# A change to a kernel

A Trainium2 kernel in Tile for eight cores. Each change is traced through the code before it is run; then its result is given, and at the end why.

## The reference

~~~python
import numpy as np
import jax
import jax.numpy as jnp
def _softmax(x, axis=-1):
    return jax.nn.softmax(x, axis=axis)
def _gelu(x):
    return jax.nn.gelu(x, approximate=True)
def _silu(x):
    return jax.nn.silu(x)
def _sigmoid(x):
    return jax.nn.sigmoid(x)
def _layernorm(x, axis=-1, eps=1e-05):
    m = jnp.mean(x, axis=axis, keepdims=True)
    v = jnp.var(x, axis=axis, keepdims=True)
    return (x - m) / jnp.sqrt(v + eps)
def _scatter_add(tgt, idx, src, axis=0):
    return tgt.at[idx].add(src)
def _segment_sum(src, seg, n):
    return jax.ops.segment_sum(src, seg, n)
kernel_name = 'mk_macaron_d1_jaxref_r4_72aa84'
def setup_float32(seed: int=0):
    np.random.seed(seed)
    _w = jnp.asarray
    def _L0_attn_setup():
        import jax, jax.numpy as jnp
        import numpy as np
        B, S, D = (2, 512, 512)
        N_HEADS, N_KV_HEADS = (16, 4)
        HEAD_DIM = D // N_HEADS
        def _apply_rope(xh, positions):
            Dh = xh.shape[-1]
            half = Dh // 2
            freqs = 1.0 / 10000.0 ** (jnp.arange(half, dtype=jnp.float32) / half)
            angles = positions[:, None].astype(jnp.float32) * freqs[None, :]
            cos, sin = (jnp.cos(angles), jnp.sin(angles))
            xp = xh.reshape(*xh.shape[:-1], half, 2)
            x0, x1 = (xp[..., 0], xp[..., 1])
            r0 = x0 * cos - x1 * sin
            r1 = x0 * sin + x1 * cos
            return jnp.stack([r0, r1], axis=-1).reshape(xh.shape)
        key = jax.random.key(0)
        ks = jax.random.split(key, 5)
        x = jax.random.normal(ks[0], (B, S, D), dtype=jnp.float32)
        W_q = jax.random.normal(ks[1], (D, D), dtype=jnp.float32) * 0.02
        W_k = jax.random.normal(ks[2], (D, N_KV_HEADS * HEAD_DIM), dtype=jnp.float32) * 0.02
        W_v = jax.random.normal(ks[3], (D, N_KV_HEADS * HEAD_DIM), dtype=jnp.float32) * 0.02
        W_o = jax.random.normal(ks[4], (D, D), dtype=jnp.float32) * 0.02
        return {'x': x, 'W_q': W_q, 'W_k': W_k, 'W_v': W_v, 'W_o': W_o}
    _L0_attn_in = _L0_attn_setup()
    def _L0_ffn_setup():
        import jax, jax.numpy as jnp
        import numpy as np
        def _sparsify_2to4(h):
            B, S, I = h.shape
            g = h.reshape(B, S, I // 4, 4)
            a = jnp.abs(g)
            _, idx = jax.lax.top_k(a, 2)
            pos = jnp.arange(4)
            mask = (pos == idx[..., 0:1]) | (pos == idx[..., 1:2])
            return (g * mask.astype(g.dtype)).reshape(B, S, I)
        key = jax.random.key(0)
        k1, k2, k3, k4 = jax.random.split(key, 4)
        B, S, H, I = (4, 512, 512, 2048)
        x = jax.random.normal(k1, (B, S, H), dtype=jnp.float32)
        w_gate = jax.random.normal(k2, (H, I), dtype=jnp.float32) / np.sqrt(H)
        w_up = jax.random.normal(k3, (H, I), dtype=jnp.float32) / np.sqrt(H)
        w_down = jax.random.normal(k4, (I, H), dtype=jnp.float32) / np.sqrt(I)
        return {'x': x, 'w_gate': w_gate, 'w_up': w_up, 'w_down': w_down}
    _L0_ffn_in = _L0_ffn_setup()
    _d = {'L0_attn_x': _L0_attn_in['x'], 'L0_attn_W_q': _L0_attn_in['W_q'], 'L0_attn_W_k': _L0_attn_in['W_k'], 'L0_attn_W_v': _L0_attn_in['W_v'], 'L0_attn_W_o': _L0_attn_in['W_o'], 'L0_ffn_w_gate': _L0_ffn_in['w_gate'], 'L0_ffn_w_up': _L0_ffn_in['w_up'], 'L0_ffn_w_down': _L0_ffn_in['w_down']}
    _x0 = _d['L0_attn_x']
    _d['L0_attn_x'] = jax.random.normal(jax.random.fold_in(jax.random.key(0), 1), (8, 512, 512), dtype=_x0.dtype)
    del _x0
    return _d
def reference_float32(L0_attn_x, L0_attn_W_q, L0_attn_W_k, L0_attn_W_v, L0_attn_W_o, L0_ffn_w_gate, L0_ffn_w_up, L0_ffn_w_down):
    def _L0_attn_ref(x, W_q, W_k, W_v, W_o):
        import jax, jax.numpy as jnp
        import numpy as np
        B, S, D = (2, 512, 512)
        N_HEADS, N_KV_HEADS = (16, 4)
        HEAD_DIM = D // N_HEADS
        def _apply_rope(xh, positions):
            Dh = xh.shape[-1]
            half = Dh // 2
            freqs = 1.0 / 10000.0 ** (jnp.arange(half, dtype=jnp.float32) / half)
            angles = positions[:, None].astype(jnp.float32) * freqs[None, :]
            cos, sin = (jnp.cos(angles), jnp.sin(angles))
            xp = xh.reshape(*xh.shape[:-1], half, 2)
            x0, x1 = (xp[..., 0], xp[..., 1])
            r0 = x0 * cos - x1 * sin
            r1 = x0 * sin + x1 * cos
            return jnp.stack([r0, r1], axis=-1).reshape(xh.shape)
        b, s, d = x.shape
        positions = jnp.arange(s)
        rep = N_HEADS // N_KV_HEADS
        Q = (x @ W_q).reshape(b, s, N_HEADS, HEAD_DIM).transpose(0, 2, 1, 3)
        K = (x @ W_k).reshape(b, s, N_KV_HEADS, HEAD_DIM).transpose(0, 2, 1, 3)
        V = (x @ W_v).reshape(b, s, N_KV_HEADS, HEAD_DIM).transpose(0, 2, 1, 3)
        Qr = _apply_rope(Q, positions)
        K_rep = jnp.tile(K, (1, rep, 1, 1))
        V_rep = jnp.tile(V, (1, rep, 1, 1))
        Kr = _apply_rope(K_rep, positions)
        scores = jnp.einsum('bhqd,bhkd->bhqk', Qr, Kr) / HEAD_DIM ** 0.5
        weights = jax.nn.softmax(scores, axis=-1)
        out = jnp.einsum('bhqk,bhkd->bhqd', weights, V_rep)
        out = out.transpose(0, 2, 1, 3).reshape(b, s, d)
        return out @ W_o
    def _L0_ffn_ref(x, w_gate, w_up, w_down):
        import jax, jax.numpy as jnp
        import numpy as np
        def _sparsify_2to4(h):
            B, S, I = h.shape
            g = h.reshape(B, S, I // 4, 4)
            a = jnp.abs(g)
            _, idx = jax.lax.top_k(a, 2)
            pos = jnp.arange(4)
            mask = (pos == idx[..., 0:1]) | (pos == idx[..., 1:2])
            return (g * mask.astype(g.dtype)).reshape(B, S, I)
        h = jax.nn.silu(jnp.einsum('bsh,hi->bsi', x, w_gate)) * jnp.einsum('bsh,hi->bsi', x, w_up)
        h_sparse = _sparsify_2to4(h)
        return jnp.einsum('bsi,ih->bsh', h_sparse, w_down)
    x = L0_attn_x
    x = x + 0.5 * _L0_ffn_ref(_layernorm(x, axis=-1), L0_ffn_w_gate, L0_ffn_w_up, L0_ffn_w_down)
    x = x + _L0_attn_ref(_layernorm(x, axis=-1), L0_attn_W_q, L0_attn_W_k, L0_attn_W_v, L0_attn_W_o)
    x = x + 0.5 * _L0_ffn_ref(_layernorm(x, axis=-1), L0_ffn_w_gate, L0_ffn_w_up, L0_ffn_w_down)
    return x
_drawn_inputs = setup_float32
def setup_float32(seed=0):
    import zlib
    import numpy as np
    out = dict(_drawn_inputs(seed))
    spreads = {}
    factors = {'L0_attn_W_q': 8.0, 'L0_attn_W_k': 8.0, 'L0_attn_W_v': 5.002, 'L0_attn_W_o': 5.093}
    for name, (base, spread) in spreads.items():
        noise = np.random.default_rng([zlib.crc32(name.encode()), seed]).standard_normal(out[name].shape)
        drawn = base * np.exp(spread * noise) if base else spread * noise
        out[name] = jnp.asarray(drawn.astype(out[name].dtype))
    for name, factor in factors.items():
        out[name] = (out[name] * factor).astype(out[name].dtype)
    return out
def setup_inputs():
    return {k: jnp.asarray(v).astype(jnp.bfloat16) for k, v in setup_float32(0).items()}
def reference(**inputs):
    out = reference_float32(**{k: v.astype(jnp.float32) for k, v in inputs.items()})
    return jax.tree.map(lambda v: v.astype(jnp.bfloat16), out)
~~~

## The kernel

This version passes the check below.

~~~python
import numpy as np
import concourse.bass as bass
from concourse import mybir
BF = mybir.dt.bfloat16
F16 = mybir.dt.float16
F32 = mybir.dt.float32
I16 = mybir.dt.int16
U16 = mybir.dt.uint16
Alu = mybir.AluOpType
Act = mybir.ActivationFunctionType
AX = mybir.AxisListType.X
D, S, I = 512, 512, 2048
EPS = 1e-5
def input_shard_spec():
    return {"L0_attn_x": (("core_a", "core_b", "hbm"), None, None)}
def _tables():
    half = 16
    freqs = 1.0 / 10000.0 ** (np.arange(half, dtype=np.float32) / half)
    ang = np.arange(S, dtype=np.float32)[:, None] * freqs[None, :]
    cos, sin = np.cos(ang).astype(np.float32), np.sin(ang).astype(np.float32)
    c = np.zeros((32, S), np.float32)
    s = np.zeros((32, S), np.float32)
    c[0::2], c[1::2] = cos.T, cos.T
    s[0::2], s[1::2] = -sin.T, sin.T
    swap = np.zeros((128, 128), np.float32)
    for i in range(128):
        swap[i, i ^ 1] = 1.0
    r = np.float32(32.0 ** -0.25)
    return np.tile(c, (4, 1)) * r, np.tile(s, (4, 1)) * r, swap, np.eye(128, dtype=np.float32)
def kernel(tc, ins, outs):
    nc = tc.nc
    x_in = ins["L0_attn_x"]
    out = outs[0]
    V, A, G, PE = nc.vector, nc.scalar, nc.gpsimd, nc.tensor
    const = tc.sbuf_pool(name="const", bufs=1)
    work = tc.sbuf_pool(name="work", bufs=2)
    psum = tc.psum_pool(name="psum", bufs=1)
    with const as cp, work as wp, psum as pp:
        head = tc.manual_schedule()
        head.__enter__()
        xb = [cp.tile([128, D], BF, name=f"xb{t}") for t in range(4)]
        xr = x_in[0].rearrange("(t p) d -> t p d", p=128)
        ctab, stab, swapm, eye = _tables()
        ident = cp.tile([128, 128], F16, name="ident")
        swp = cp.tile([128, 128], F16, name="swp")
        cos_t = cp.tile([128, S], F16, name="cos_t")
        sin_t = cp.tile([128, S], F16, name="sin_t")
        wg = [cp.tile([128, 4, 512], BF, name=f"wg{b}") for b in range(4)]
        wu = [cp.tile([128, 4, 512], BF, name=f"wu{b}") for b in range(4)]
        wd = [cp.tile([128, 4, 512], BF, name=f"wd{b}") for b in range(4)]
        wq = cp.tile([128, 4, 512], BF, name="wq")
        wk = cp.tile([128, 4, 128], BF, name="wk")
        wv = cp.tile([128, 4, 128], BF, name="wv")
        wo = cp.tile([128, 4, 512], BF, name="wo")
        gr = ins["L0_ffn_w_gate"].rearrange("(k p) i -> p k i", p=128)
        ur = ins["L0_ffn_w_up"].rearrange("(k p) i -> p k i", p=128)
        dr = ins["L0_ffn_w_down"].rearrange("(b p j) h -> b p j h", p=128, j=4)
        def ld_g(e, b):
            e.dma_start(out=wg[b][:], in_=gr[:, :, b * 512:(b + 1) * 512])
        def ld_u(e, b):
            e.dma_start(out=wu[b][:], in_=ur[:, :, b * 512:(b + 1) * 512])
        def ld_d(e, b):
            e.dma_start(out=wd[b][:], in_=dr[b])
        def ld_w(e, dst, name):
            e.dma_start(out=dst[:], in_=ins[name].rearrange("(k p) i -> p k i", p=128))
        sy, sc = nc.sync, nc.scalar
        sy.dma_start(out=xb[0][:], in_=xr[0])
        sc.dma_start(out=xb[1][:], in_=xr[1])
        G.dma_start(out=ident[:], in_=nc.inline_tensor(eye, name="eye_c")[:, :])
        ld_g(sy, 0)
        ld_u(sc, 0)
        sy.dma_start(out=xb[2][:], in_=xr[2])
        sy.dma_start(out=xb[3][:], in_=xr[3])
        ld_g(sy, 1)
        ld_u(sy, 1)
        ld_d(sy, 0)
        ld_g(sy, 2)
        ld_u(sy, 2)
        ld_d(sy, 1)
        ld_g(sy, 3)
        ld_u(sy, 3)
        ld_d(sy, 2)
        ld_d(sy, 3)
        ld_w(sy, wk, "L0_attn_W_k")
        ld_w(sy, wq, "L0_attn_W_q")
        ld_w(sy, wv, "L0_attn_W_v")
        ld_w(sy, wo, "L0_attn_W_o")
        G.dma_start(out=swp[:], in_=nc.inline_tensor(swapm, name="swap_c")[:, :])
        G.dma_start(out=cos_t[:], in_=nc.inline_tensor(ctab, name="cos_c")[:, :])
        G.dma_start(out=sin_t[:], in_=nc.inline_tensor(stab, name="sin_c")[:, :])
        two_eye = cp.tile([128, 128], BF, name="two_eye")
        G.dma_start(out=two_eye[:], in_=nc.inline_tensor(2.0 * eye, name="eye2_c")[:, :])
        nhalf = cp.tile([128, 1], F32, name="nhalf")
        G.memset(nhalf[:], -0.5)
        warm = cp.tile([128, 1], F32, name="warm")
        A.activation(warm[:], nhalf[:], Act.Silu)
        vv = cp.tile([128, 4, 4, 33], F16, name="vv")
        turn = [0]
        def bank(tag="sa"):
            return pp.tile([128, 512], F32, name="sa", tag="sa", bufs=6)
        def bank2():
            turn[0] = (turn[0] + 1) % 3
            tag = "sb" if turn[0] == 0 else "sa"
            return [bank(tag), bank(tag)]
        def acc_tile(i, shape):
            return pp.tile(shape, F32, name=f"acc{i}", tag=f"acc{i}", bufs=1)
        def ln_stats(src):
            st = wp.tile([128, 6], F32, name="bnst", tag="bnst", bufs=3)
            V.bn_stats(st[:], src)
            return src, st
        def ln_rstd(sv, eps=EPS):
            src, st = sv
            mv = wp.tile([128, 2], F32, name="bnmv", tag="bnmv", bufs=3)
            rs = wp.tile([128, 2], F32, name="bnrs", tag="bnrs", bufs=3)
            V.bn_aggr(mv[:], st[:])
            V.tensor_scalar(rs[:, 0:1], mv[:, 1:2], eps, None, Alu.add)
            G.tensor_tensor(rs[:, 1:2], rs[:, 0:1], nhalf[:], Alu.pow)
            return src, mv, rs
        def ln_norm(sv):
            src, mv, rs = sv
            xn = wp.tile([128, D], F16, name="xn", tag="xn", bufs=3)
            V.tensor_scalar(xn[:], src, mv[:, 0:1], rs[:, 1:2], Alu.subtract, Alu.mult)
            return xn
        def ln_a(*srcs, eps=EPS):
            st = [ln_stats(x)[1] for x in srcs]
            mv = wp.tile([128, 2, 2], F32, name="bnmv2", tag="bnmv2", bufs=2)
            rs = wp.tile([128, 2, 2], F32, name="bnrs2", tag="bnrs2", bufs=2)
            for i in range(2):
                V.bn_aggr(mv[:, i, :], st[i][:])
            V.tensor_scalar(rs[:, 0, :], mv[:, :, 1], eps, None, Alu.add)
            G.tensor_tensor(rs[:, 1, :], rs[:, 0, :], nhalf[:].to_broadcast([128, 2]), Alu.pow)
            return [ln_norm((x, mv[:, i, :], rs[:, :, i])) for i, x in enumerate(srcs)]
        def t_tile(tag="sa"):
            return pp.tile([128, 4, 128], F16, name="tp", tag="sa" if tag == "sb" else tag, bufs=1 if tag == "acc0" else 6)
        def ln_b(xn, dstT, t, tag="sa"):
            tp = t_tile(tag)
            for k in range(4):
                PE.transpose(tp[:, k, :], xn[:, k * 128:(k + 1) * 128], ident[:])
            A.copy(dstT[:, :, t * 128:(t + 1) * 128], tp[:])
        class Ffn:
            def __init__(self, xT, c0, n, tanh=False):
                self.xT, self.c0, self.n, self.tanh = xT, c0, n, tanh
                self.s, self.hs = {}, {}
            def mm(self, ps, w, b, j0, js):
                n = self.n
                lw = w[b][:].rearrange("p k (c j) -> p k j c", j=4)
                for j in js:
                    for k in range(4):
                        PE.matmul(ps[:, j * n:(j + 1) * n], lhsT=lw[:, k, j0 + j, :],
                                  rhs=self.xT[:, k, self.c0:self.c0 + n], start=(k == 0), stop=(k == 3))
            def gu(self, b):
                n, J = self.n, 512 // self.n
                s16 = wp.tile([128, 4, n], F16, name="s16", tag="s16", bufs=3)
                u16 = wp.tile([128, 4, n], F16, name="u16", tag="u16", bufs=2)
                for j0 in range(0, 4, J):
                    gp, up = bank2()
                    self.mm(gp, wg, b, j0, range(J))
                    A.activation(s16[:, j0:j0 + J, :], gp[:].rearrange("p (j n) -> p j n", j=J), Act.Silu)
                    self.mm(up, wu, b, j0, range(J))
                    A.copy(u16[:, j0:j0 + J, :], up[:].rearrange("p (j n) -> p j n", j=J))
                self.s[b] = s16, u16
            def gu_steps(self, b):
                n = self.n
                if self.tanh:
                    if b % 2 == 0:
                        self.pair = wp.tile([128, 4, 2 * n], F16, name="s16", tag="s16", bufs=3)
                        self.s[b] = self.pair, None
                    s16 = self.pair[:, :, n * (b % 2):n * (b % 2 + 1)]
                    u16 = wp.tile([128, 4, n], F16, name="u16", tag="u16", bufs=2)
                else:
                    s16 = wp.tile([128, 4, n], F16, name="s16", tag="s16", bufs=3)
                    u16 = wp.tile([128, 4, n], F16, name="u16", tag="u16", bufs=2)
                    self.s[b] = s16, u16
                gp = bank("sb")
                gv = gp[:].rearrange("p (j n) -> p j n", j=4)
                self.mm(gp, wg, b, 0, (0, 1))
                yield 1
                self.mm(gp, wg, b, 0, (2, 3))
                if self.tanh:
                    t16 = wp.tile([128, 4, n], F16, name="t16", tag="t16", bufs=1)
                    g16 = wp.tile([128, 4, n], F16, name="g16", tag="g16", bufs=1)
                    self.t16 = t16
                    A.activation(t16[:], gv, Act.Tanh, scale=0.5)
                    A.copy(g16[:], gv)
                    V.tensor_scalar(t16[:], t16[:], 1.0, None, Alu.add)
                    G.tensor_tensor(t16[:], t16[:], g16[:], Alu.mult)
                else:
                    A.activation(s16[:], gv, Act.Silu)
                yield 1
                up = bank("sb")
                self.mm(up, wu, b, 0, (0, 1))
                yield 1
                self.mm(up, wu, b, 0, (2, 3))
                A.copy(u16[:], up[:].rearrange("p (j n) -> p j n", j=4))
                if self.tanh:
                    G.tensor_tensor(s16, t16[:], u16[:], Alu.mult)
                yield 1
            def sp(self, b, hmul=None):
                for _ in self.sp_steps(b, hmul):
                    pass
            def sp_steps(self, b, hmul=None):
                s16, u16 = self.s.pop(b)
                n = 2 * self.n if self.tanh else self.n
                if self.tanh:
                    h = s16
                else:
                    h = wp.tile([128, 4, n], F16, name="h", tag="h", bufs=2)
                    V.tensor_tensor(h[:], s16[:], u16[:], Alu.mult)
                ab = wp.tile([128, 7, n], F16, name="ab", tag="ab", bufs=2)
                if self.tanh:
                    yield 1
                V.tensor_single_scalar(ab[:, 0:4, :].bitcast(U16), h[:].bitcast(U16), 0x7FFF, Alu.bitwise_and)
                V.tensor_scalar(ab[:, 4:7, :].bitcast(I16), ab[:, 0:3, :].bitcast(I16), 1, None, Alu.add)
                yield 1
                mx = wp.tile([128, 2, 2, n], F16, name="mx", tag="mx", bufs=1)
                V.tensor_tensor(mx[:, 0], ab[:, 2:5:2, :], ab[:, 3:6:2, :], Alu.max)
                V.tensor_tensor(mx[:, 1], ab[:, 2:5:2, :], ab[:, 3:6:2, :], Alu.min)
                yield 1
                th = wp.tile([128, 2, 2, n], F16, name="th", tag="th", bufs=1)
                a0 = ab[:, 1:5, :]
                pr = bass.AP(a0.tensor, a0.offset, [list(a0.ap[0]), [2 * n, 2], [3 * n, 2], [1, n]])
                def bc(i):
                    return mx[:, i].unsqueeze(2).to_broadcast([128, 2, 2, n])
                V.tensor_tensor(th[:], pr, bc(0), Alu.min)
                yield 1
                V.tensor_tensor(th[:], th[:], bc(1), Alu.max)
                if self.tanh:
                    yield 1
                mk = wp.tile([128, 4, n], F16, name="mk", tag="mk", bufs=2)
                V.tensor_tensor(mk[:], ab[:, 0:4, :], th[:].rearrange("p a b n -> p (a b) n"), Alu.is_ge)
                hs = wp.tile([128, 4, n], F16, name="hs", tag="hs", bufs=4)
                if self.tanh:
                    for i in range(2):
                        c = slice(i * self.n, i * self.n + self.n)
                        G.tensor_tensor(hs[:, :, c], mk[:, :, c], h[:, :, c], Alu.mult)
                        self.hs[b + i] = hs[:, :, c]
                else:
                    (hmul or G).tensor_tensor(hs[:], mk[:], h[:], Alu.mult)
                    self.hs[b] = hs
                yield 1
            def dn(self, b, accs, res=None):
                hs = self.hs.pop(b)
                for tt, acc in enumerate(accs):
                    if b == 0 and res is not None:
                        PE.matmul(acc[:], lhsT=two_eye[:], rhs=res[tt][:], start=True, stop=False)
                    for j in range(4):
                        PE.matmul(acc[:], lhsT=hs[:, j, tt * 128:(tt + 1) * 128], rhs=wd[b][:, j, :],
                                  start=(b == 0 and j == 0 and res is None), stop=(b == 3 and j == 3))
        x1 = [cp.tile([128, D], F16, name=f"x1_{t}") for t in range(4)]
        x2 = [cp.tile([128, D], F32, name=f"x2_{t}") for t in range(4)]
        xT1 = cp.tile([128, 4, S], F16, name="xT1")
        xT2 = cp.tile([128, 4, S], F16, name="xT2")
        xT3 = xT1
        qT = [cp.tile([128, S], F16, name=f"qT{m}") for m in range(4)]
        kz = [cp.tile([128, S], F16, name=f"kz{g}") for g in range(4)]
        def proj_mm(lw, c0):
            ps = bank()
            for k in range(4):
                PE.matmul(ps[:, 0:256], lhsT=lw(k), rhs=xT2[:, k, c0:c0 + 256], start=(k == 0), stop=(k == 3))
            return ps
        def q_cp(ps, dst, c0):
            q16 = wp.tile([128, 256], F16, name="q16", tag="q16", bufs=8)
            A.copy(q16[:], ps[:, 0:256])
            return q16, dst, c0
        def rope_proj(dst, lw, c0):
            return q_cp(proj_mm(lw, c0), dst, c0)
        def q_mm(half, m):
            return proj_mm(lambda k: wq[:, k, m * 128:(m + 1) * 128], half * 256)
        def rope_fin(st):
            for _ in rope_steps(st):
                pass
        def rope_steps(st, dv=False):
            q16, dst, c0 = st
            n = 256
            ps = bank()
            PE.matmul(ps[:, 0:n], lhsT=swp[:], rhs=q16[:], start=True, stop=True)
            yield 1
            yield 1
            t1 = wp.tile([128, n], F16, name="t1", tag="t1", bufs=2)
            t2 = wp.tile([128, n], F16, name="t2", tag="t2", bufs=2)
            G.tensor_tensor(t1[:], q16[:], cos_t[:, c0:c0 + n], Alu.mult)
            if dst is None and c0 > 0:
                V.tensor_tensor(t2[:], ps[:, 0:n], sin_t[:, c0:c0 + n], Alu.mult)
                for g in range(4):
                    r = slice(32 * g, 32 * g + 32)
                    V.tensor_tensor(kz[g][r, c0:c0 + n], t1[r, :], t2[r, :], Alu.add)
                return
            if dv:
                V.tensor_tensor(t2[:], ps[:, 0:n], sin_t[:, c0:c0 + n], Alu.mult)
            else:
                A.copy(t2[:], ps[:, 0:n])
                G.tensor_tensor(t2[:], t2[:], sin_t[:, c0:c0 + n], Alu.mult)
            if dst is None:
                G.tensor_tensor(t2[:], t2[:], t1[:], Alu.add)
                for g in range(4):
                    r = slice(32 * g, 32 * g + 32)
                    A.copy(kz[g][r, c0:c0 + n], t2[r, :])
            else:
                G.tensor_tensor(dst[:, c0:c0 + n], t1[:], t2[:], Alu.add)
        def k_proj(half):
            return rope_proj(None, lambda k: wk[:, k, :], half * 256)
        def q_proj(half, m):
            return rope_proj(qT[m], lambda k: wq[:, k, m * 128:(m + 1) * 128], half * 256)
        def k_tile(t):
            ps = bank()
            for k in range(4):
                PE.matmul(ps[:, 0:128], lhsT=wk[:, k, :], rhs=xT2[:, k, t * 128:(t + 1) * 128], start=(k == 0), stop=(k == 3))
            q16 = wp.tile([128, 128], F16, name="k16", tag="k16", bufs=2)
            A.copy(q16[:], ps[:, 0:128])
            return q16, slice(t * 128, (t + 1) * 128)
        def k_fin(ks):
            t1 = wp.tile([128, 256], F16, name="kt1", tag="kt1", bufs=1)
            t2 = wp.tile([128, 256], F16, name="kt2", tag="kt2", bufs=1)
            for i, (q16, c) in enumerate(ks):
                ps = bank()
                PE.matmul(ps[:, 0:128], lhsT=swp[:], rhs=q16[:], start=True, stop=True)
                d = slice(128 * i, 128 * i + 128)
                V.tensor_tensor(t1[:, d], q16[:], cos_t[:, c], Alu.mult)
                V.tensor_tensor(t2[:, d], ps[:, 0:128], sin_t[:, c], Alu.mult)
            for g in range(4):
                r = slice(32 * g, 32 * g + 32)
                V.tensor_tensor(kz[g][r, 256:512], t1[r, :], t2[r, :], Alu.add)
        def v_proj(t):
            ps = bank()
            for k in range(4):
                PE.matmul(ps[:, 0:128], lhsT=xT2[:, k, t * 128:(t + 1) * 128], rhs=wv[:, k, :], start=(k == 0), stop=(k == 3))
            A.copy(vv[:, t, :, 0:32], ps[:, 0:128].rearrange("p (g d) -> p g d", g=4))
        def two():
            return [acc_tile(i, [128, 512]) for i in range(2)]
        def emit1(t0, acc):
            for i in range(2):
                V.scalar_tensor_tensor(x1[t0 + i][:], acc[i][:], 0.5, xb[t0 + i][:], Alu.mult, Alu.add)
            return ln_a(x1[t0][:], x1[t0 + 1][:])
        fa, fb = Ffn(xT1, 0, 256), Ffn(xT1, 256, 256)
        xn = ln_a(xb[0][:], xb[1][:])
        for t in range(2):
            ln_b(xn[t], xT1, t)
        fa.gu(0)
        xn = ln_a(xb[2][:], xb[3][:])
        for g in range(4):
            G.memset(kz[g][:], 0.0)
        G.memset(vv[:], 1.0)
        head.__exit__(None, None, None)
        fa.sp(0)
        for t in range(2):
            ln_b(xn[t], xT1, 2 + t)
        fa.gu(1)
        fa.sp(1)
        fa.gu(2)
        acc = two()
        fa.dn(0, acc)
        fa.sp(2)
        fa.gu(3)
        fa.dn(1, acc)
        fa.sp(3)
        fb.gu(0)
        fa.dn(2, acc)
        fb.sp(0)
        fb.gu(1)
        fa.dn(3, acc)
        xn = emit1(0, acc)
        fb.sp(1)
        fb.gu(2)
        acc = two()
        fb.dn(0, acc, xb[2:4])
        fb.sp(2)
        fb.gu(3)
        A.activation(warm[:], fb.s[3][0][:, 3, 255:256], Act.Exp)
        fb.dn(1, acc)
        for t in range(2):
            ln_b(xn[t], xT2, t)
        fb.sp(3, V)
        kp = k_proj(0)
        qp = [q_proj(0, m) for m in range(2)]
        fb.dn(2, acc)
        rope_fin(kp)
        v_proj(0)
        v_proj(1)
        with tc.manual_schedule(engines={mybir.EngineType.DVE, mybir.EngineType.Pool, mybir.EngineType.PE, mybir.EngineType.Activation}):
            fb.dn(3, acc)
            a0 = ln_rstd(ln_stats(acc[0][:]), 4.0 * EPS)
            a1 = ln_rstd(ln_stats(acc[1][:]), 4.0 * EPS)
            n0, n1 = ln_norm(a0), ln_norm(a1)
            qm = [q_mm(0, m) for m in (2, 3)]
            rope_fin(qp[0])
            qp += [q_cp(ps, qT[2 + i], 0) for i, ps in enumerate(qm)]
            ln_b(n0, xT2, 2)
            tp = t_tile()
            for k in range(4):
                PE.transpose(tp[:, k, :], n1[:, k * 128:(k + 1) * 128], ident[:])
            V.tensor_copy(xT2[:, :, 384:512], tp[:])
            A.activation(x1[2][:], acc[0][:], Act.Copy, scale=0.5)
            ks = [k_tile(2), k_tile(3)]
            A.activation(x1[3][:], acc[1][:], Act.Copy, scale=0.5)
            k_fin(ks)
            rope_fin(qp[1])
            v_proj(2)
            v_proj(3)
        pend, av, o16 = {}, {}, {}
        cur = {}
        AHEAD = 2
        PAIR = 32
        def s_mm(i):
            t, m, g = i // 16, i // 4 % 4, i % 4
            ps = bank()
            PE.matmul(ps[:], lhsT=qT[m][:, t * 128:(t + 1) * 128], rhs=kz[g][:], start=True, stop=True)
            cur[i] = ps
        def s_pair(i):
            t, m, g = i // 16, i // 4 % 4, i % 4
            pss = [bank(), bank()]
            for d in range(2):
                r = slice(32 * (g + d), 32 * (g + d) + 32)
                PE.matmul(pss[d][:], lhsT=qT[m][r, t * 128:(t + 1) * 128], rhs=kz[g + d][r, :], start=True, stop=True)
                cur[i + d] = pss[d]
        def score(i):
            t, m, g = i // 16, i // 4 % 4, i % 4
            if g == 0:
                cur["p"] = wp.tile([128, 4, 512], F16, name="p16", tag="p16", bufs=3)
                cur["n"] = wp.tile([128, 4], F32, name="nm", tag="nm", bufs=4)
            p16, nm, ps = cur["p"], cur["n"], cur.pop(i)
            V.tensor_reduce(nm[:, g:g + 1], ps[:], AX, Alu.max, negate=True)
            A.activation(p16[:, g, :], ps[:], Act.Exp, bias=nm[:, g:g + 1])
            if g == 3:
                pT = wp.tile([128, 16, 128], F16, name="pT", tag="pT", bufs=3)
                nc.sync.dma_start_transpose(pT[:], p16[:].rearrange("p g k -> p (g k)"))
                pend[t, m] = pT
        def av_steps(t, m):
            if m == 0:
                o16[t] = wp.tile([128, 16, 32], F16, name="o16", tag="o16", bufs=2)
            if m % 2 == 0:
                av[t] = acc_tile(0 if (t, m) == (0, 2) else 1, [128, 8, 33])
            a = av[t]
            pT = pend.pop((t, m))
            for g in range(4):
                for kt in range(4):
                    PE.matmul(a[:, 4 * (m % 2) + g, :], lhsT=pT[:, 4 * g + kt, :], rhs=vv[:, kt, g, :],
                              start=(kt == 0), stop=(kt == 3))
                if g < 3 and m != 3:
                    yield 1
            if m % 2 == 1:
                yield 1
                rc = wp.tile([128, 8], F32, name="rc", tag="rc", bufs=2)
                V.reciprocal(rc[:], a[:, :, 32])
                V.tensor_tensor(o16[t][:, 4 * m - 4:4 * m + 4, :], a[:, :, 0:32],
                                rc[:].unsqueeze(2).to_broadcast([128, 8, 32]), Alu.mult)
            yield 1
        def fin_steps(t):
            tag = ("sb", "acc0", "sa", "sa")[t]
            tp = t_tile(tag)
            of = o16.pop(t)[:].rearrange("p h d -> p (h d)")
            for k in range(4):
                PE.transpose(tp[:, k, :], of[:, k * 128:(k + 1) * 128], ident[:])
            oT = wp.tile([128, 4, 128], F16, name="oT", tag="oT", bufs=2)
            for _ in range(0 if t == 0 else 1):
                yield 1
            (V.tensor_copy if t == 0 else A.copy)(oT[:], tp[:])
            for _ in range(1 if t == 0 else 1):
                yield 1
            ps = acc_tile(0, [128, 512]) if tag == "acc0" else bank(tag)
            PE.matmul(ps[:], lhsT=ident[:], rhs=x1[t][:], start=True, stop=False)
            for k in range(4):
                PE.matmul(ps[:], lhsT=oT[:, k, :], rhs=wo[:, k, :], start=False, stop=(k == 3))
            for _ in range(1 if t == 0 else 1):
                yield 1
            sv = x2[t][:], ln_stats(ps[:])[1]
            A.copy(x2[t][:], ps[:])
            for _ in range(0 if t == 0 else 1):
                yield 1
            sv = ln_rstd(sv)
            for _ in range(1 if t == 0 else 1):
                yield 1
            xn = ln_norm(sv)
            for _ in range(0 if t == 0 else 1):
                yield 1
            tp = t_tile()
            for k in range(4):
                PE.transpose(tp[:, k, :], xn[:, k * 128:(k + 1) * 128], ident[:])
            for _ in range(1 if t == 0 else 1):
                yield 1
            (V.tensor_copy if t == 0 else A.copy)(xT3[:, :, t * 128:(t + 1) * 128], tp[:])
        def q_steps(half, m):
            ps = q_mm(half, m)
            yield 1
            st = q_cp(ps, qT[m], half * 256)
            for _ in range(5):
                yield 1
            yield from rope_steps(st, True)
        yb = xb
        PIECES = [(0, 0, 512), (1, 0, 512), (2, 0, 512), (3, 0, 256), (3, 256, 256)]
        every = [cp.tile([128, 8, n], BF, name=f"every{i}") for i, (t, c, n) in enumerate(PIECES)]
        f2 = [Ffn(xT3, t * 128, 128, tanh=(t < 2)) for t in range(4)]
        acc2 = {}
        def emit2(p):
            t, c, n = PIECES[p]
            V.scalar_tensor_tensor(yb[t][:, c:c + n], acc2[p][:, 0:n], 0.25 if f2[t].tanh else 0.5,
                                   x2[t][:, c:c + n], Alu.mult, Alu.add)
        LAG = 2
        unit_at = [29, 34, 39, 44, 50, 54, 58, 62, 66, 70, 74, 78, 82, 86, 90, 94]
        live, spq, dnq, at = [], [], [], {}
        def start(sub, g):
            at.setdefault(sub, []).append(g)
        def dn_steps(i):
            t, b = divmod(i, 4)
            ps = [p for p in range(5) if PIECES[p][0] == t]
            if b == 0:
                for k, p in enumerate(ps):
                    acc2[p] = bank() if k else acc_tile(1 if t == 2 else 0, [128, 512])
            hs = f2[t].hs.pop(b)
            for p in ps:
                _, c, n = PIECES[p]
                for j in range(4):
                    PE.matmul(acc2[p][:, 0:n], lhsT=hs[:, j, :], rhs=wd[b][:, j, c:c + n],
                              start=(b == 0 and j == 0), stop=(b == 3 and j == 3))
                    if j % len(ps) == len(ps) - 1 and j < 3:
                        yield 1
                if b == 3:
                    emit2(p)
                    done.append(p)
                if p != ps[-1]:
                    yield 1
        done = []
        for s in range(16):
            start([10, 14, 18, 22, 28, 32, 36, 39, 44, 48, 52, 55, 60, 64, 68, 71][s], av_steps(s // 4, s % 4))
        for t in range(4):
            start([24, 41, 57, 73][t], fin_steps(t))
        for m in range(4):
            start([0, 3, 6, 9][m], q_steps(1, m))
        for u in range(16):
            start(unit_at[u], f2[u // 4].gu_steps(u % 4))
        sp_at = {unit_at[u] + 8: u - 1 for u in (1, 3, 5, 7)}
        sp_at.update({unit_at[u] + 5: u for u in range(8, 16)})
        def run_sub(i):
            if i + AHEAD < 64:
                if i < PAIR:
                    s_mm(i + AHEAD)
                elif i % 2 == 0:
                    s_pair(i + AHEAD)
            if i < 64:
                score(i)
            live.extend(at.pop(i, []))
            if i in sp_at:
                u = sp_at.pop(i)
                spq.append((u, f2[u // 4].sp_steps(u % 4, V if u >= 8 else None)))
            for g in list(live):
                if not next(g, 0):
                    live.remove(g)
            for _ in range(len(spq)):
                u, g = spq[0]
                if not next(g, 0):
                    spq.pop(0)
                    if u < 8:
                        dnq.extend([(i + 4, dn_steps(u)), (i + 5, dn_steps(u + 1))])
                    else:
                        dnq.append((i + 3 if u < 12 else unit_at[15] + 4, dn_steps(u)))
                    if not spq:
                        break
            for _ in range(2 if i >= 72 and len(dnq) > 1 else 1):
                if dnq and dnq[0][0] <= i and not next(dnq[0][1], 0):
                    dnq.pop(0)
        OPEN = 70
        pool_order = tc.manual_schedule(engines={mybir.EngineType.Pool})
        step_order = tc.manual_schedule(engines={mybir.EngineType.PE, mybir.EngineType.DVE, mybir.EngineType.Activation})
        step_order.__enter__()
        for i in range(AHEAD):
            s_mm(i)
        live.extend([rope_steps(qp[2], True), rope_steps(qp[3], True)])
        for i in range(OPEN):
            if i == 32:
                step_order.__exit__(None, None, None)
            if i == 50:
                pool_order.__enter__()
            run_sub(i)
            if i == unit_at[8]:
                A.activation(warm[:], f2[1].t16[:, 3, 127:128], Act.Silu)
        orr = out.rearrange("r (t p) d -> t p r d", p=128)
        with tc.collective(replica_groups=[list(range(8))], shared_outs=[e[:] for e in every], sems=5) as cc:
            incs, got = {}, {}
            def send(p):
                t, c, n = PIECES[p]
                incs[p] = cc.remote_dma_broadcast_einops(every[p][:], yb[t][:, c:c + n], remote_sem=cc.sems[p], repeat="R p f -> S p R f")
            def recv(p):
                t, c, n = PIECES[p]
                cc.wait_inc(cc.sems[p], incs[p], acquire=[every[p][:]])
                nc.sync.dma_start(out=orr[t][:, :, c:c + n], in_=every[p][:])
            i = OPEN
            while at or live or spq or dnq or sp_at:
                run_sub(i)
                for p in done:
                    if p not in incs:
                        send(p)
                        got[p] = i + 5
                for p in list(got):
                    if got[p] <= i and p < 3:
                        recv(p)
                        got.pop(p)
                i += 1
            for p in sorted(got):
                recv(p)
        pool_order.__exit__(None, None, None)
~~~

## The check

Each version is built for the chip and then run in the instruction-level simulator with its race detector on. The run must end, and the outputs must be finite and agree with the reference within bounds. A version can fail by a data race, a semaphore race, a deadlock, NaN or inf, wrong values, a read of memory that it has not written, or a refusal by the build. The simulator fills memory that was never written with NaN and refuses most reads of bytes that still belong to an earlier tile. Tile gives a tile its slot at its first write; tiles of one tag take their slots in the order in which the code first writes them, while other ready work may be reordered; a deadlock over slots is found when the kernel is built.

## Change 1, to the kernel above

~~~diff
--- before.py
+++ after.py
@@ -399,7 +399,7 @@
         pend, av, o16 = {}, {}, {}
         cur = {}
         AHEAD = 2
-        PAIR = 32
+        PAIR = 24
         def s_mm(i):
             t, m, g = i // 16, i // 4 % 4, i % 4
             ps = bank()
@@ -495,7 +495,7 @@
             V.scalar_tensor_tensor(yb[t][:, c:c + n], acc2[p][:, 0:n], 0.25 if f2[t].tanh else 0.5,
                                    x2[t][:, c:c + n], Alu.mult, Alu.add)
         LAG = 2
-        unit_at = [29, 34, 39, 44, 50, 54, 58, 62, 66, 70, 74, 78, 82, 86, 90, 94]
+        unit_at = [29, 33, 37, 41, 46, 50, 54, 58, 62, 66, 70, 74, 78, 82, 86, 90]
         live, spq, dnq, at = [], [], [], {}
         def start(sub, g):
             at.setdefault(sub, []).append(g)
~~~

### Trace

1. Hunk 1 sets `PAIR` from 32 to 24, so scores are issued by `s_pair` from sub-step 24 on. It touches `qT`, `kz`, `cur` and tag `sa` (6 PSUM banks). Hunk 2 moves the starts in `unit_at`: f2[0] 29,33,37,41; f2[1] 46,50,54,58; f2[2] 62,66,70,74; f2[3] 78,82,86,90. `sp_at`, the dn times, the Silu warm-up and the reads of `xT3`, `s16`, `u16`, `hs` and `acc` follow.

2. Does the hand-over lose or repeat a score? At i=23 `s_mm(25)` fills `cur[25]`. At i=24 `s_pair(26)` fills 26 and 27, and i=25 issues nothing. At i=62, 64 is not below 64. Indices stay contiguous.

3. Does a 32-row matmul give the same score? Rows outside 32g..32g+31 of `kz[g]` are zeroed by `G.memset(kz[g][:], 0.0)`, so dropping them changes nothing. Start rows are 0/32 or 64/96, legal by the Trainium skill's TensorE page. Its PSUM page says that row tiles must not share a bank; `pss` has two separate bank tiles. This closes.

4. Can `sa` run out while `step_order` fixes the order up to i=32? At 24, banks 24..27 are open; score(24) closes one before fin(0) takes its transpose tile, giving four. At 26: 26..29 plus fin(0)'s `ps`, five. At 28: 28..31 plus the second transpose tile, five. At 30: 30..33 plus `gp`, five. All closing readers come earlier in code than the next take. Six is not exceeded.

5. Later bank counts: at 48, 48..51 plus the fin(1) transpose tile make five, since `gp` closed at 47. At 58, 58..61 plus fin(2)'s tile make five. At 60, 60..63 plus `ps` make five. No slot cycle appears.

6. Are the `sp` times still valid? `sp_at` gives 41:0, 49:2, 58:4, 66:6, then 67,71,...,95, without colliding keys. Unit 1 ends at 36, before 41. `s16` has 3 buffers: pair 0 is last used at 46, pair 1 at 54, when pair 3 starts. Pair 3 finishes near 69, before unit 10 takes its slot at 70. No cycle here.

7. `hs` has 4 buffers; dn(1) ends near 58 and dn(3) near 66, before the fifth and sixth tiles of about 74 on. `acc1` for t=2 opens near 78, after the last av reader near 72. The warm-up at 62 reads `f2[1].t16`, written by unit 7 at 59. These close.

8. Who writes the slice of `xT3` that each unit reads, and when? `mm` reads `self.xT[:, k, self.c0:self.c0 + n]`. `fin_steps(t)` writes it last, at `(V.tensor_copy if t == 0 else A.copy)(xT3[...], tp[:])`. For t=0 there are four yields: 24+4 = 28, before unit 0 at 29.

9. For t=1 the yields come after the transposes, after the `oT` copy, after the `ps` matmuls, after stats, after rstd, after norm and after the second transposes: seven. fin(1) starts at 41, so its copy is traced at 48. Unit 4 starts at 46 and runs `self.mm(gp, wg, b, 0, (0, 1))` there and `(2, 3)` at 47, both ahead of the write.

10. The `up` matmuls come at 48 and 49. fin(1) entered `live` earlier, so its copy precedes the first of them. Only the gate of b=0 sees old data.

11. The same count for t=2 gives 57+7 = 64 against unit 8 at 62; for t=3, 73+7 = 80 against unit 12 at 78. Three of the four token tiles are affected. The old starts 50, 66 and 82 each fell after the copies.

12. Does this surface as an unwritten read or a race? `xT3 = xT1`, and `ln_b(xn[t], xT1, ...)` filled all its columns, so the bytes are valid and finite. Tile records a read before a later write and orders it so; no race results, and no wait for the new value.

13. How large is the error? The gate of 512 of the 2048 hidden units uses the layernorm of the input, before the first FFN and attention. Both change x substantially, W_v and W_o being scaled by about 5. A quarter of silu(g) is wrong for 384 of 512 tokens, also altering the 2:4 choice: an output error of several percent.

14. Weighing: slots, banks and pairs close. The premature gate reads are certain in code order on every schedule and give finite wrong outputs; the bounds' exact size is not printed. Wrong values are expected.

Verdict before the run: it gives wrong values (chance of passing: 4 in 100).

### Result

The version gave wrong values.

~~~text
AssertionError: relative error 3.403328e-02 > 2e-2
assert 0.0340332820358552 < 0.02
~~~

## Trying a fix

Steps 9 to 11 already find this fault: units 4, 8 and 12 start at 46, 62 and 78, before the `xT3` copies of 48, 64 and 80. The stale gate inputs give the message's relative error 3.403328e-02, above its 2e-2. A repair has to start those units no earlier than their copies.

~~~diff
--- before.py
+++ after.py
@@ -496,5 +496,5 @@
                                    x2[t][:, c:c + n], Alu.mult, Alu.add)
         LAG = 2
-        unit_at = [29, 33, 37, 41, 46, 50, 54, 58, 62, 66, 70, 74, 78, 82, 86, 90]
+        unit_at = [29, 33, 37, 41, 48, 52, 56, 60, 64, 68, 72, 76, 80, 84, 88, 92]
         live, spq, dnq, at = [], [], [], {}
         def start(sub, g):
~~~

Units 4, 8 and 12 now share a sub-step with their copies, but each `fin_steps` entered `live` earlier, so its copy is traced first. `sp_at` becomes 41, 49, 60, 68, then 69 to 97 by fours, without collision. From sub-step 48 on, tag `sa` peaks at five of six banks, around 48, 58 and 60. Pair 3 in `s16` is last read at 71, before unit 10 writes at 73. A fault hidden behind the value check is the remaining risk. Chance of passing: 92 in 100.

The patched version passed the check.

The pass confirms that units 4, 8 and 12 may share a sub-step with their `xT3` copies, and the patch cures the fault; the patched version was not run on a chip. `PAIR = 24` and the starts 33, 37 and 41 stay. From unit 4 on, starts are two sub-steps earlier than before the change instead of four. Units 5 to 7, 9 to 11 and 13 to 15 moved along without need, and no run tested them apart.

## Why change 1 failed

The deciding rule comes from the code and Tile's tracking: a dependency follows trace order, so a read traced before a write is kept before it, and nothing makes it wait for the new value. Before the change, each of the three first units started two sub-steps after its copy. A chip would be harmed as well, since the built program itself holds the early reads.

The trace in hindsight. The decision came in steps 8 to 12, which recount correctly.

Two numbers are off, without effect. Step 6 has unit 10 take its slot at 70; its `s16` is first written by the Silu activation of its second step, at 71, which leaves more room after 69. Step 7 puts "the fifth and sixth tiles of about 74 on"; `hs` is first written for unit 8 at sub-step 72 and for unit 9 at 75, because two `spq` entries give two steps per sub-step. The slots they take were last read near 58 and 66, so the step still closes.

Step 13's "several percent" was an estimate, and the measured error bears it out. The patched version keeps `PAIR = 24` and passes, which bears out steps 2 and 3.

To carry over. When start times of interleaved generators are moved, count the producer's yields to its last write and compare that sub-step with each consumer's first read. Where the two fall in one sub-step, the order in `live` decides. Where the buffer is the same tile as an older one and already filled, as `xT3 = xT1` is, a too-early read is finite and ordered, so it shows only as wrong values.
